# A change to a kernel

A Trainium2 kernel in Tile. Each change is traced through the code before it is run; then its result is given, and at the end why.

## The kernel

This version passes the check below. Parts that the changes do not touch are left out, as marked.

~~~python
from contextlib import ExitStack
import concourse.bass as bass
import concourse.tile as tile
from concourse import mybir
from concourse.masks import make_identity
from concourse._compat import with_exitstack
F32 = mybir.dt.float32
U8 = mybir.dt.uint8
I32 = mybir.dt.int32
AF = mybir.ActivationFunctionType
ALU = mybir.AluOpType
AX = mybir.AxisListType
P = 128
# ... lines 14 to 19 left out
def kernel_body(ctx: ExitStack, tc: tile.TileContext, a: dict, out: bass.AP):
    nc = tc.nc
    x, lat = a["x"], a["ctx_1024"]
    B, S, D = x.shape
    M = lat.shape[1]
    wq, wkv, wo = a["L0_xattn_Wq"], a["L0_xattn_Wkv"], a["L0_xattn_Wo"]
    INNER = wq.shape[1]
    DH = 64
    H = INNER // DH
    NC = D // P
    NI = INNER // P
    NT = S // P
    NK = NT + 1
    KEYS = S + M
    E = a["L0_ffn_router_w"].shape[1]
    RH = a["L0_ffn_routed_w1"].shape[2]
    NS, _, SH = a["L0_ffn_shared_w1"].shape
    NRC = RH // P
    NTT = B * NT
    TB = 512
    NTB = B * S // TB
    TPB = TB // P
    NL = 2 * NTT + E - 1
    const = ctx.enter_context(tc.tile_pool(name="const", bufs=1))
# ... lines 44 to 51 stand in the diff
    cs = [ac.tile([M, D], F32, name=f"c{b}") for b in range(B)]
    wkv_c = wkv.rearrange("(c p) f -> p c f", p=P)
    def load_x(b, g):
        nc.sync.dma_start(
            out=xs[b][:, 4 * g : 4 * g + 4, :],
            in_=x[b, 4 * g * P : (4 * g + 4) * P, :].rearrange("(t p) d -> p t d", p=P),
        )
    with tc.manual_schedule(engines={mybir.EngineType.SP}):
        load_x(0, 0)
        load_x(0, 1)
        for b in range(B):
# ... lines 63 to 67 left out
    nc.scalar.dma_start(out=wkv_sb[:, :, :INNER], in_=wkv_c[:, :, :INNER])
    nc.scalar.dma_start(out=wq_sb, in_=wq.rearrange("(c p) f -> p c f", p=P))
    nc.scalar.dma_start(out=wkv_sb[:, :, INNER:], in_=wkv_c[:, :, INNER:])
    def column(name):
        t = ac.tile([P, NC], F32, name=f"col_{name}")
# ... lines 73 to 75 left out
    def head_column(name):
        t = ac.tile([P, 1], F32, name=f"col_{name}")
# ... lines 78 to 110 left out
    nc.vector.tensor_scalar(out=upto, in0=tileno, scalar1=float(P), scalar2=None, op0=ALU.mult)
    mbias = []
    for b in range(B):
        m32 = ac.tile([P, M // 4], I32, name=f"m32_{b}")
        nc.gpsimd.dma_start(out=m32, in_=a["mask"][b].partition_broadcast(P))
        mb = ac.tile([P, M + KEYS], F32, name=f"mbias{b}")
        nc.gpsimd.memset(mb[:, M:KEYS], 0.0)
        for o in (0, KEYS):
            nc.vector.tensor_scalar(
                out=mb[:, o : o + M], in0=m32.bitcast(U8), scalar1=1.0, scalar2=MASKED,
                op0=ALU.subtract, op1=ALU.mult,
            )
        mbias.append(mb)
    dram = ctx.enter_context(tc.tile_pool(name="dram", bufs=1, space=bass.MemoryType.DRAM))
    sorted_x = dram.tile([(NL + 1) * P, D], F32, name="sorted_x")
    sorted_y = dram.tile([NL * P, D], F32, name="sorted_y")
    def zero_fill():
        for i in range(0, (NL + 1) * P, 4 * P):
            nc.sync.dma_start(
                out=sorted_x[i : i + 4 * P, :].rearrange("(p r) d -> p (r d)", p=P), in_=mbias[0][:, M:KEYS]
            )
    h2T = [keep.tile([P, NC, TB], F32, name=f"h2T{i}") for i in range(NTB)]
    h2 = dram.tile([NTT * P, D], F32, name="h2")
    logits = keep.tile([P, NTT, E], F32, name="logits")
    def power(pool, o, v, tag, op, const_):
        n = o.shape[1]
        t = pool.tile([P, NT], F32, tag=tag, name=tag)[: o.shape[0], :n]
        nc.vector.tensor_scalar(out=t, in0=v, scalar1=const_, scalar2=None, op0=op)
# ... lines 139 to 145 stand in the diff
        sm = at.enter_context(tc.tile_pool(name="sm", bufs=4))
        ps_tp = at.enter_context(tc.tile_pool(name="ps_tp", bufs=2, space=bass.MemoryType.PSUM))
        ps_po = at.enter_context(tc.tile_pool(name="ps_po", bufs=1, space=bass.MemoryType.PSUM))
        NB = 5
        SCW = NB * TB
        MID = 2 * TB
        def stats(v, mv):
            st = sm.tile([P, nc.vector.BN_STATS_DIM], F32, tag="st", name="st")[: v.shape[0], :]
            nc.vector.bn_stats(out=st, in_=v)
            nc.vector.bn_aggr(out=mv, in_=st)
        kc = kvp.tile([P, NI, 2, M], F32, name="kc")
        nc.gpsimd.memset(kc, 0.0)
        vc = kvp.tile([P, NI, 2, DH], F32, name="vc")
# ... lines 159 to 165 stand in the diff
                self.kind = next(gen, None)
            def run(self):
                self.kind = next(self.gen, None)
        def run_one(lanes, kinds):
            for lane in lanes:
                while lane and lane[0].kind is None:
                    lane.pop(0)
                if lane and lane[0].kind in kinds:
                    kind = lane[0].kind
                    lane[0].run()
                    return kind
            return None
        def normalized(b, xhT):
            xt, ct = xs[b], cs[b]
            HT = NT // 2
            yield ANY
            mv = [sm.tile([P, HT, 2], F32, name=f"mv{h}", bufs=2) for h in range(2)]
            r1 = [sm.tile([P, HT], F32, name=f"r1{h}", bufs=2) for h in range(2)]
            r2 = [sm.tile([P, HT], F32, name=f"r2{h}", bufs=2) for h in range(2)]
            def two_stats(h, i):
                stats(xt[:, h * HT + i, :], mv[h][:, i, :])
                yield ANY
                stats(xt[:, h * HT + i + 1, :], mv[h][:, i + 1, :])
            def first(h):
                power(sm, r1[h], mv[h][:, :, 1], "ve", ALU.add, LN_EPS)
            def second(h):
                v2 = sm.tile([P, HT], F32, name="v2", bufs=2)
                nc.vector.tensor_tensor(out=v2, in0=mv[h][:, :, 1], in1=r1[h], op=ALU.mult)
                nc.vector.tensor_tensor(out=v2, in0=v2, in1=r1[h], op=ALU.mult)
                power(sm, r2[h], v2, "ve", ALU.add, LN_EPS)
            yield from two_stats(0, 0)
            yield ANY
            yield from two_stats(0, 2)
            first(0)
            yield ANY
            yield from two_stats(1, 0)
            second(0)
            yield ANY
            yield from two_stats(1, 2)
            first(1)
            mvc = sm.tile([P, 2], F32, name="mvc")[:M, :]
            rc = sm.tile([P, 1], F32, name="rc")[:M, :]
            for h in range(2):
                yield ANY
                nc.vector.tensor_tensor(out=r2[h], in0=r2[h], in1=r1[h], op=ALU.mult)
                if h == 0:
                    second(1)
# ... lines 213 to 219 stand in the diff
                        )
                        xns.append(xn)
                    yield TP
                    pst = transposes_of("pst")
                    for k, xn in enumerate(xns):
                        for c in range(NC):
                            nc.tensor.transpose(pst[:, 2 * c + k, :], xn[:, c * P : (c + 1) * P], ident)
                    o = (h * HT + i) * P
                    for c in range(NC):
                        nc.scalar.activation(
                            xhT[:, c, o : o + 2 * P], pst[:, 2 * c : 2 * c + 2, :].rearrange("p t k -> p (t k)"),
                            AF.Identity, bias=llb[:, c : c + 1], scale=llw[:, c : c + 1],
                        )
                    yield ANY
                if h == 0:
                    yield HALF
# ... lines 236 to 242 stand in the diff
            yield TP
            psc = transposes_of("psc")[:, :NC, :M]
            for c in range(NC):
                nc.tensor.transpose(psc[:, c, :], cn[:, c * P : (c + 1) * P], ident[:M, :M])
            for c in range(NC):
                for o in (S, KEYS):
                    nc.scalar.activation(
                        xhT[:, c, o : o + M], psc[:, c, :], AF.Identity,
                        bias=lxb[:, c : c + 1], scale=lxw[:, c : c + 1],
                    )
        def project(pp, xhT, cols, w, w0):
            for c in range(NC):
                nc.tensor.matmul(
                    pp, xhT[:, c, cols], w[:, c, w0 : w0 + INNER], start=(c == 0), stop=(c == NC - 1)
                )
        def norms(pp):
            n = pp.shape[0]
            sq = wk.tile([P, INNER], F32, tag="sq", name="sq", bufs=1)[:n, :]
            nc.scalar.activation(sq, pp, AF.Square)
            ss = sm.tile([P, H], F32, name="ss")[:n, :]
            nc.vector.tensor_reduce(
                out=ss, in_=sq.rearrange("p (h d) -> p h d", d=DH), axis=AX.X, op=ALU.add
            )
            rn = sm.tile([P, H], F32, name="rn")[:n, :]
            power(sm, rn, ss, "se", ALU.max, L2_EPS * L2_EPS)
# ... lines 268 to 274 stand in the diff
                in1=rn.unsqueeze(2).to_broadcast([n, H, DH]),
                op=ALU.mult,
            )
            return nn
        def transposed(nn):
            n = nn.shape[0]
            pt = transposes_of("pt")[:, :, :n]
# ... lines 282 to 291 stand in the diff
            def normalize():
                for which, t, pp, rn in raw:
                    normed.append((which, t, l2_normed(pp, rn)))
                raw.clear()
            def turn(keep_):
                while len(normed) > keep_:
                    which, t, nn = normed.pop(0)
                    pt = transposed(nn)
                    if t == NT:
                        for r in range(2):
                            rows = slice(r * DH, (r + 1) * DH)
                            nc.vector.tensor_scalar(
                                out=kc[rows, :, r, :], in0=pt[rows, :, :], scalar1=ks[rows, :],
                                scalar2=None, op0=ALU.mult,
                            )
                    elif which == "k":
                        nc.vector.tensor_scalar(
                            out=kT[:, :, t * P : (t + 1) * P], in0=pt, scalar1=ks, scalar2=None, op0=ALU.mult
                        )
                    else:
                        nc.scalar.activation(
                            qT[:, :, t * P : (t + 1) * P], pt, AF.Identity, bias=0.0, scale=qs
                        )
            for t in range(NK):
                cols = slice(t * P, min((t + 1) * P, KEYS))
                n = cols.stop - cols.start
                for which in ("k", "q") if t < NT else ("k",):
                    pp = bank(n)
                    project(pp, xhT, cols, wkv_sb if which == "k" else wq_sb, 0)
# ... lines 321 to 326 stand in the diff
                    nc.scalar.copy(v[:, t, :], pv)
                else:
                    for r in range(2):
                        rows = slice(r * DH, (r + 1) * DH)
                        nc.scalar.copy(
                            vc[rows, :, r, :], pv[rows, :].rearrange("p (j r d) -> p j r d", r=2, d=DH)[:, :, r, :]
                        )
                between(t)
            normalize()
            turn(0)
            return kT, qT, v
        TG = 2
        GW = TG * P
        NG = NT // TG
        def attended(b, g, oT, sums):
            xt = xs[b][:, g * TG : (g + 1) * TG, :]
            both = [P, TG, D]
            yield LITTLE
            ri = sm.tile([P, TG, NI, 2], F32, name="ri", bufs=2)
            nc.vector.reciprocal(ri, sums)
            rw = wk.tile([P, TG, NI, P], F32, tag="rw", name="rw", bufs=1)
            nc.gpsimd.tensor_copy(
                rw.rearrange("p t j (r d) -> p (t j r) d", d=DH),
                ri.rearrange("p t j r -> p (t j r)").unsqueeze(2).to_broadcast([P, TG * H, DH]),
            )
            for i in range(TG):
                yield TP
                rt = transposes_of("rt")
                for j in range(NI):
                    nc.tensor.transpose(rt[:, j, :], rw[:, i, j, :], ident)
                rb = wk.tile([P, NI, P], F32, tag="rb", name="rb", bufs=1)
                nc.scalar.copy(rb, rt)
                dst = oT[:, :, i * P : (i + 1) * P]
                nc.gpsimd.tensor_tensor(out=dst, in0=dst, in1=rb, op=ALU.mult)
            yield PO
            y_ps = ps_po.tile([P, TB], F32, tag="po", name="y_ps")
            for i in range(TG):
                for c in range(NI):
                    nc.tensor.matmul(
                        y_ps[:, i * D : (i + 1) * D], oT[:, c, i * P : (i + 1) * P], wo_sb[:, c, :],
                        start=(c == 0), stop=(c == NI - 1),
                    )
            y = wk.tile(both, F32, tag="y", name="y", bufs=1)
            nc.scalar.copy(y.rearrange("p t d -> p (t d)"), y_ps)
            yield ANY
            mv = sm.tile([P, TG, 2], F32, name="mvo")
            for i in range(TG):
                stats(y[:, i, :], mv[:, i, :])
            r = sm.tile([P, TG], F32, name="ro")
            power(sm, r, mv[:, :, 1], "ve", ALU.add, LN_EPS)
            yield ANY
            for i in range(TG):
                nc.vector.tensor_scalar(
                    out=y[:, i, :], in0=y[:, i, :], scalar1=mv[:, i, 0:1], scalar2=r[:, i : i + 1],
                    op0=ALU.subtract, op1=ALU.mult,
                )
            nc.gpsimd.tensor_tensor(out=y, in0=y, in1=low.unsqueeze(1).to_broadcast(both), op=ALU.mult)
            nc.gpsimd.tensor_tensor(out=y, in0=y, in1=lob.unsqueeze(1).to_broadcast(both), op=ALU.add)
            nc.gpsimd.tensor_tensor(out=xt, in0=xt, in1=y, op=ALU.add)
            yield ANY
            mv2 = sm.tile([P, TG, 2], F32, name="mv2")
            for i in range(TG):
                stats(xt[:, i, :], mv2[:, i, :])
            r2 = sm.tile([P, TG], F32, name="r2b")
            power(sm, r2, mv2[:, :, 1], "ve", ALU.add, LN_EPS)
            yield ANY
# ... lines 393 to 399 stand in the diff
                )
                nc.sync.dma_start(out=h2[(b * NT + t) * P : (b * NT + t + 1) * P, :], in_=hn)
                hns.append(hn)
            yield TP
            ph = transposes_of("ph")
            for i, hn in enumerate(hns):
                for c in range(NC):
                    nc.tensor.transpose(ph[:, 2 * c + i, :], hn[:, c * P : (c + 1) * P], ident)
            g0 = b * NT + g * TG
            t0 = g0 % TPB
            hT = h2T[g0 // TPB][:, :, t0 * P : t0 * P + GW]
            nc.scalar.copy(hT, ph.rearrange("p (c t) k -> p c (t k)", c=NC))
            if g % 2 == 0:
                return
            yield TP
            pr = transposes_of("pr")
            for i in range(2 * TG):
                for c in range(NC):
                    nc.tensor.matmul(
                        pr[:, 0, i * E : (i + 1) * E], h2T[g0 // TPB][:, c, i * P : (i + 1) * P], rw_sb[:, c, :],
                        start=(c == 0), stop=(c == NC - 1),
                    )
            nc.vector.tensor_copy(
                logits[:, g0 - TG : g0 + TG, :].rearrange("p t e -> p (t e)"), pr[:, 0, : 2 * TG * E]
            )
        def attention(b, kT, qT, v, ps_sc, lanes):
            steps = [(g, j, i) for g in range(NG) for j in range(NI) for i in range(TG)]
            state = {}
            def scores(u, half):
                g, j, i = steps[u]
                t = g * TG + i
                q = qT[:, j, t * P : (t + 1) * P]
                if half == 0:
                    state["sc", u] = ps_sc.tile([P, SCW], F32, tag="sc", name="sc")
                sc = state["sc", u]
                for r in range(2):
                    rows = slice(r * DH, (r + 1) * DH)
# ... lines 437 to 445 left out
            def probs(u):
                g, j, i = steps[u]
                sc = state.pop(("sc", u))
                if i == 0 and j == 0:
                    state["sums", g] = sm.tile([P, TG, NI, 2], F32, name="sums", bufs=3)
# ... lines 451 to 463 left out
            def transpose_probs(u, r):
                g, j, i = steps[u]
                both = state["p", u]
                if r == 0 and i == 0:
                    state["pT", g, j] = big.tile([P, 2 * NT + 1, GW], F32, tag="big", name="pT")
                pT = state["pT", g, j]
                cols = slice(i * P, (i + 1) * P)
                p = both[:, r * (KEYS + M) : r * (KEYS + M) + S]
                for k in range(2):
                    tp = transposes_of("tp")
                    for c in range(4):
                        nc.tensor.transpose(tp[:, c, :], p[:, (4 * k + c) * P : (4 * k + c + 1) * P], ident)
                    dst = pT[:, r * NT + 4 * k : r * NT + 4 * k + 4, cols]
                    if r == 1:
                        nc.scalar.copy(dst, tp)
                    else:
                        nc.vector.tensor_copy(dst, tp)
            def transpose_context(u):
                g, j, i = steps[u]
                tp = transposes_of("tp")
                nc.tensor.transpose(tp[:, 0, :], state.pop(("p", u))[:, S : S + 2 * M], ident)
                nc.vector.tensor_copy(state["pT", g, j][:, 2 * NT, i * P : (i + 1) * P], tp[:, 0, :])
            def weighted(g, j, c):
                if c == 0:
                    state["po"] = ps_po.tile([P, TB], F32, tag="po", name="po")[:, :GW]
                po = state["po"]
                pT = state["pT", g, j]
                if c == NT:
                    nc.tensor.matmul(
                        po, vc[:, j, :, :].rearrange("p r d -> p (r d)"), pT[:, 2 * NT, :], start=False, stop=True
                    )
                else:
                    for r in range(2):
                        h = 2 * j + r
                        nc.tensor.matmul(
                            po[r * DH : (r + 1) * DH, :], v[:, c, h * DH : (h + 1) * DH],
                            pT[:, r * NT + c, :], start=(c == 0), stop=False,
                        )
                if c == NK - 1:
                    if j == 0:
                        state["oT"] = wk.tile([P, NI, GW], F32, tag="oT", name="oT")
# ... lines 505 to 596 stand in the diff
        def choose():
            score = logits
            nc.vector.tensor_scalar(
                out=score, in0=score, scalar1=-1.0, scalar2=87.0, op0=ALU.mult, op1=ALU.min
            )
            nc.scalar.activation(score, score, AF.Exp)
            nc.vector.tensor_scalar(out=score, in0=score, scalar1=1.0, scalar2=None, op0=ALU.add)
            nc.vector.reciprocal(score, score)
            sel = small(every, "sel", tag="t0")
            nc.vector.tensor_tensor(
                out=sel, in0=score, in1=ebias.unsqueeze(1).to_broadcast(every), op=ALU.add
            )
            best = small([P, NTT], "best")
            hot = [small(every, f"hot{k}") for k in range(2)]
            for k in range(2):
# ... lines 612 to 615 left out
                nc.vector.tensor_tensor(
                    out=hot[k], in0=hot[k], in1=revidx.unsqueeze(1).to_broadcast(every), op=ALU.mult
# ... lines 618 to 622 left out
                if k == 0:
                    nc.vector.scalar_tensor_tensor(
                        out=sel, in0=hot[0], scalar=-BIG, in1=sel, op0=ALU.mult, op1=ALU.add
                    )
            both = small(every, "both", tag="t1")
            nc.vector.tensor_tensor(out=both, in0=hot[0], in1=hot[1], op=ALU.add)
            return score, hot, both
        def place(score, hot, both):
# ... lines 631 to 653 left out
            tiles = small([P, E], "tiles")
# ... lines 655 to 665 left out
            past = small([1, NL, E], "past")
            nc.vector.tensor_tensor(
                out=past, in0=ends[:1, :].unsqueeze(1).to_broadcast([1, NL, E]),
                in1=tileno[:1, :].unsqueeze(2).to_broadcast([1, NL, E]), op=ALU.is_le,
            )
            expert = small([1, NL], "expert")
            nc.vector.tensor_reduce(out=expert, in_=past, axis=AX.X, op=ALU.add)
            nc.vector.tensor_scalar(
                out=expert, in0=expert, scalar1=float(E - 1), scalar2=None, op0=ALU.min
            )
            expert_i = small([1, NL], "expert_i", I32)
            nc.vector.tensor_copy(expert_i, expert)
            first = small([P, E], "first")
            nc.vector.tensor_tensor(out=first, in0=ends, in1=tiles, op=ALU.subtract)
            nc.vector.tensor_scalar(out=first, in0=first, scalar1=float(P), scalar2=None, op0=ALU.mult)
            row_ = small(every, "row_")
            nc.vector.tensor_tensor(out=row_, in0=cum, in1=before, op=ALU.add)
            nc.vector.tensor_tensor(out=row_, in0=row_, in1=total, op=ALU.subtract)
            nc.vector.tensor_tensor(
                out=row_, in0=row_, in1=first.unsqueeze(1).to_broadcast(every), op=ALU.add
            )
            rows, gate = [], []
            for k in range(2):
                picked = small(every, "picked", tag="t1")
                nc.vector.tensor_tensor(out=picked, in0=hot[k], in1=row_, op=ALU.mult)
                r = small([P, NTT], f"rows{k}")
                nc.vector.tensor_reduce(out=r, in_=picked, axis=AX.X, op=ALU.add)
                ri = small([P, NTT], f"rows_i{k}", I32)
                nc.vector.tensor_copy(ri, r)
                rows.append(ri)
            for k in range(2):
                nc.vector.tensor_tensor(out=hot[k], in0=hot[k], in1=score, op=ALU.mult)
                gt = small([P, NTT], f"gate{k}")
# ... lines 699 to 723 stand in the diff
                        po, gT[:, f, i * P : (i + 1) * P], sw3[:, f, :],
                        start=(f == 0), stop=(f == SH // P - 1),
# ... lines 726 to 736 stand in the diff
                        in_=hg, in_offset=None,
                    ).ins
                    for other in made:
                        tc.declare_no_dep(ins, other, reason="rows of different tokens or choices")
                    made.append(ins)
            return made
        def routed(expert_i, scattered):
            xT, hid, gTs, es = {}, {}, {}, {}
            def enter(j):
                xr = xp.tile([P, D], F32, name="xr")
                ins = nc.sync.dma_start(out=xr, in_=sorted_x[j * P : (j + 1) * P, :]).ins
                for other in scattered:
                    tc.add_manual_dep(ins, other.name, landed, reason="any of them may write its rows")
                pt = ps_t.tile([P, NC, P], F32, tag="pt", name="ptx")
                for c in range(NC):
                    nc.tensor.transpose(pt[:, c, :], xr[:, c * P : (c + 1) * P], ident)
                xT[j] = xp.tile([P, NC, P], F32, name="xT")
                nc.scalar.copy(xT[j], pt)
            def first(j):
                if j % 8 == 0:
                    n = min(8, NL - j)
                    _, vals = nc.values_load_multi_w_load_instructions(
                        expert_i[:1, j : j + n], engines=[mybir.EngineType.PE], min_val=0, max_val=E - 1,
                        skip_runtime_bounds_check_because="a count of at most E ends, cut at E - 1",
                    )
                    for i in range(n):
                        es[j + i] = vals[i]
                ph = ps_h.tile([P, 2, RH], F32, tag=f"ph{j % 2}", name="phr")
                w = rw12.rearrange("p c e i f -> p c (e i f)")
                for c in range(NC):
                    nc.tensor.matmul(
                        ph.rearrange("p i f -> p (i f)"), xT[j][:, c, :],
                        w[:, c, bass.ds(es[j] * (2 * RH), 2 * RH)],
                        start=(c == 0), stop=(c == NC - 1),
                    )
                sl = xp.tile([P, RH], F32, name="slr")
                nc.scalar.activation(sl, ph[:, 0, :], AF.Silu)
                hid[j] = xp.tile([P, RH], F32, name="hid")
                nc.vector.tensor_tensor(out=hid[j], in0=ph[:, 1, :], in1=sl, op=ALU.mult)
            def turn(j):
                pt = ps_t.tile([P, NRC, P], F32, tag="pt", name="ptg")
                for f in range(NRC):
                    nc.tensor.transpose(pt[:, f, :], hid[j][:, f * P : (f + 1) * P], ident)
                gTs[j] = xp.tile([P, NRC, P], F32, name="gTr")
                nc.vector.tensor_copy(gTs[j], pt)
            def second(j):
                po = ps_o.tile([P, D], F32, tag="po", name="por")
                w = rw3.rearrange("p c e d -> p c (e d)")
                for f in range(NRC):
                    nc.tensor.matmul(
                        po, gTs[j][:, f, :], w[:, f, bass.ds(es[j] * D, D)],
                        start=(f == 0), stop=(f == NRC - 1),
                    )
                y = yp.tile([P, D], F32, name="y")
                nc.scalar.copy(y, po)
                nc.sync.dma_start(out=sorted_y[j * P : (j + 1) * P, :], in_=y)
            for j in range(-2, NL + 1):
                if 0 <= j + 2 < NL:
                    enter(j + 2)
                if 0 <= j + 1 < NL:
                    first(j + 1)
                if 0 <= j < NL:
                    turn(j)
                if 0 <= j - 1 < NL:
                    second(j - 1)
# ... lines 802 to 808 stand in the diff
                )
                nc.vector.scalar_tensor_tensor(
                    out=xt, in0=y, scalar=gate[k][:, g : g + 1], in1=xt, op0=ALU.mult, op1=ALU.add
                )
        def store(g):
# ... lines 814 to 836 stand in the diff
    "L0_xattn_Wq", "L0_xattn_Wkv", "L0_xattn_q_scale", "L0_xattn_k_scale", "L0_xattn_Wo",
    "L0_xattn_ln_o_w", "L0_xattn_ln_o_b",
    "L0_ffn_router_w", "L0_ffn_expert_bias",
    "L0_ffn_shared_w1", "L0_ffn_shared_w2", "L0_ffn_shared_w3",
    "L0_ffn_routed_w1", "L0_ffn_routed_w2", "L0_ffn_routed_w3",
]
def kernel(**inputs):
    import numpy as _np
# ... lines 845 to 858 left out
    args["mask"] = args.pop("mask_BxS2_bk0")
# ... lines 860 to 864 left out
~~~

## The check

Each version is built for the chip and then run in the instruction-level simulator with its race detector on. The run must end, and the outputs must be finite and agree with the reference within bounds. A version can fail by a data race, a semaphore race, a deadlock, NaN or inf, wrong values, a read of memory that it has not written, or a refusal by the build. The simulator fills memory that was never written with NaN and refuses most reads of bytes that still belong to an earlier tile. Tile gives a tile its slot at its first write; tiles of one tag take their slots in the order in which the code first writes them, while other ready work may be reordered; a deadlock over slots is found when the kernel is built. The race detector takes semaphore waits and drains, with what follows from them, as order. Queue order serves between TensorE's matmuls and transposes, except in the row-tile case below; on another engine it does not order a compute instruction's write after an earlier compute instruction's read, whatever the distance. It also counts as data races, when nothing orders them, two engines on one PSUM bank and 32-partition quadrant, reads included; two matmuls from different row tiles of one tiling mode into one bank and quadrant; and two Pool instructions in which different Q7 cores both read or both write the same 16 partitions, the cores being counted from each operand's start partition. A wait on an engine's compute instruction covers its earlier compute instructions. Most reads of SBUF or PSUM bytes last written under another tensor's name are refused, padding included.

## Change 1, to the kernel above

~~~diff
--- before.py
+++ after.py
@@ -44,8 +44,10 @@
     keep = ctx.enter_context(tc.tile_pool(name="keep", bufs=1))
     at = ExitStack()
     ac = at.enter_context(tc.tile_pool(name="ac", bufs=1))
-    wkv_sb = ac.tile([P, NC, 2 * INNER], F32, name="wkv_sb")
-    wq_sb = ac.tile([P, NC, INNER], F32, name="wq_sb")
+    pj = ExitStack()
+    pw = pj.enter_context(tc.tile_pool(name="pw", bufs=1, side="right"))
+    wkv_sb = pw.tile([P, NC, 2 * INNER], F32, name="wkv_sb")
+    wq_sb = pw.tile([P, NC, INNER], F32, name="wq_sb")
     wo_sb = ac.tile([P, NI, D], F32, name="wo_sb")
     rw_sb = const.tile([P, NC, E], F32, name="rw_sb")
     xs = [keep.tile([P, NT, D], F32, name=f"x{b}") for b in range(B)]
@@ -139,7 +141,6 @@
         nc.gpsimd.tensor_tensor(out=o, in0=t, in1=neghalf[: o.shape[0], :n], op=ALU.pow)
     with at:
         kvp = at.enter_context(tc.tile_pool(name="kvp", bufs=1))
-        xp_ = at.enter_context(tc.tile_pool(name="xp_", bufs=1))
         big = at.enter_context(tc.tile_pool(name="big", bufs=2))
         prob = at.enter_context(tc.tile_pool(name="prob", bufs=2))
         wk = at.enter_context(tc.tile_pool(name="wk", bufs=2))
@@ -159,7 +160,7 @@
         nc.gpsimd.memset(vc, 0.0)
         def transposes_of(n):
             return ps_tp.tile([P, 4, P], F32, tag="tp", name=n)
-        ANY, LITTLE, TP, PO, HALF = "any", "little", "tp", "po", "half"
+        ANY, LITTLE, TP, PO, HALF, SHARED = "any", "little", "tp", "po", "half", "shared"
         class Pieces:
             def __init__(self, gen):
                 self.gen = gen
@@ -213,7 +214,7 @@
                 for i in range(0, HT, 2):
                     xns = []
                     for t in (i, i + 1):
-                        xn = wk.tile([P, D], F32, tag="hn", name="xn", bufs=3)
+                        xn = wk.tile([P, D], F32, tag="hn", name="xn", bufs=4)
                         nc.vector.tensor_scalar(
                             out=xn, in0=xt[:, h * HT + t, :], scalar1=mv[h][:, t, 0:1], scalar2=r2[h][:, t : t + 1],
                             op0=ALU.subtract, op1=ALU.mult,
@@ -236,7 +237,7 @@
             stats(ct, mvc)
             power(sm, rc, mvc[:, 1:2], "ve", ALU.add, LN_EPS)
             yield ANY
-            cn = wk.tile([P, D], F32, tag="hn", name="cn", bufs=3)[:M, :]
+            cn = wk.tile([P, D], F32, tag="hn", name="cn", bufs=4)[:M, :]
             nc.vector.tensor_scalar(
                 out=cn, in0=ct, scalar1=mvc[:, 0:1], scalar2=rc, op0=ALU.subtract, op1=ALU.mult
             )
@@ -268,7 +269,7 @@
             return rn
         def l2_normed(pp, rn):
             n = pp.shape[0]
-            nn = wk.tile([P, INNER], F32, tag="nn", name="nn", bufs=3)[:n, :]
+            nn = pw.tile([P, INNER], F32, tag="nn", name="nn", bufs=3)[:n, :]
             nc.vector.tensor_tensor(
                 out=nn.rearrange("p (h d) -> p h d", d=DH),
                 in0=pp.rearrange("p (h d) -> p h d", d=DH),
@@ -282,10 +283,10 @@
             for c in range(NI):
                 nc.tensor.transpose(pt[:, c, :], nn[:, c * P : (c + 1) * P], ident[:n, :n])
             return pt
-        def projections(xhT, ps_pp, between):
+        def projections(xhT, ps_pp, between, before_v):
             kT = kvp.tile([P, NI, S], F32, name="kT")
             qT = kvp.tile([P, NI, S], F32, name="qT")
-            v = kvp.tile([P, NT, INNER], F32, name="v")
+            v = None
             def bank(n):
                 return ps_pp.tile([P, INNER], F32, tag="pp", name="pp")[:n, :]
             raw, normed = [], []
@@ -321,6 +322,10 @@
                     normalize()
                     raw.append((which, t, pp, norms(pp)))
                     turn(1)
+                    if v is None:
+                        before_v(which)
+                if v is None:
+                    v = kvp.tile([P, NT, INNER], F32, name="v")
                 pv = bank(P)
                 project(pv, xhT, slice(t * P, (t + 1) * P), wkv_sb, INNER)
                 if t < NT:
@@ -393,7 +398,7 @@
             hns = []
             for i in range(TG):
                 t = g * TG + i
-                hn = wk.tile([P, D], F32, tag="hn", name="hn", bufs=3)
+                hn = wk.tile([P, D], F32, tag="hn", name="hn", bufs=4)
                 nc.vector.tensor_scalar(
                     out=hn, in0=xt[:, i, :], scalar1=mv2[:, i, 0:1], scalar2=r2[:, i : i + 1],
                     op0=ALU.subtract, op1=ALU.mult,
@@ -505,92 +510,138 @@
                     nc.vector.tensor_copy(state["oT"][:, j, :], po)
                     del state["pT", g, j]
             n = len(steps)
+            def values(u):
+                g, j = divmod(u // TG - 1, NI)
+                half = (NK + 1) // 2
+                for c in range(0, half) if u % TG == 0 else range(half, NK):
+                    weighted(g, j, c)
+                if u % TG == TG - 1 and j == NI - 1:
+                    lanes[0].append(Pieces(attended(b, g, state.pop("oT"), state.pop(("sums", g)))))
             scores(0, 0)
             scores(0, 1)
             probs(0)
-            for u in range(n + TG):
-                if u < n:
-                    transpose_probs(u, 0)
+            for u in range(n):
+                transpose_probs(u, 0)
                 if u + 1 < n:
                     scores(u + 1, 0)
                     scores(u + 1, 1)
                 done = run_one(lanes[:1], (ANY, LITTLE, TP) if u % TG else (ANY, LITTLE, TP, PO))
                 if done not in (TP, PO):
-                    run_one(lanes[1:], (TP,))
-                if u < n:
-                    transpose_probs(u, 1)
+                    run_one(lanes[1:2], (TP,))
+                transpose_probs(u, 1)
                 if u + 1 < n:
                     probs(u + 1)
-                w = u // TG - 1
-                if w >= 0:
-                    g, j = divmod(w, NI)
-                    half = (NK + 1) // 2
-                    for c in range(0, half) if u % TG == 0 else range(half, NK):
-                        weighted(g, j, c)
-                run_one(lanes[:1], (LITTLE,)) or run_one(lanes[1:], (ANY, HALF))
-                if u < n:
-                    transpose_context(u)
-                if w >= 0 and u % TG == TG - 1 and j == NI - 1:
-                    lanes[0].append(Pieces(attended(b, g, state.pop("oT"), state.pop(("sums", g)))))
+                if u >= TG:
+                    values(u)
+                run_one(lanes[:1], (LITTLE,)) or run_one(lanes[1:2], (ANY, HALF))
+                transpose_context(u)
                 if u == 2 * NI * TG and b == 0:
                     zero_fill()
-        every_kind = (ANY, LITTLE, TP, PO, HALF)
+            def rest():
+                yield PO
+                for u in range(n, n + TG):
+                    values(u)
+                    yield HALF
+            lanes[0].insert(0, Pieces(rest()))
+        every_kind = (ANY, LITTLE, TP, PO, HALF, SHARED)
         ordered = {
             mybir.EngineType.PE, mybir.EngineType.DVE, mybir.EngineType.Activation,
             mybir.EngineType.Pool, mybir.EngineType.SP,
         }
+        def expert(tb, half, gT):
+            rows = slice(half * GW, (half + 1) * GW)
+            for f in range(SH // P):
+                yield SHARED
+                ph = ps_sh.tile([P, 2, GW], F32, tag="ph", name="ph", bufs=3)
+                for i in range(2):
+                    for c in range(NC):
+                        nc.tensor.matmul(
+                            ph[:, i, :], sw12[:, c, i, f * P : (f + 1) * P], h2T[tb][:, c, rows],
+                            start=(c == 0), stop=(c == NC - 1),
+                        )
+                sl = wk.tile([P, INNER], F32, tag="sq", name="sl", bufs=1)[:, :GW]
+                nc.scalar.activation(sl, ph[:, 0, :], AF.Silu)
+                nc.vector.tensor_tensor(out=gT[:, f, :], in0=ph[:, 1, :], in1=sl, op=ALU.mult)
+            for i in range(TG):
+                yield SHARED
+                po = ps_sh.tile([P, D], F32, tag="po2", name="po2", bufs=2)
+                for f in range(SH // P):
+                    nc.tensor.matmul(
+                        po, gT[:, f, i * P : (i + 1) * P], sw3[:, f, :],
+                        start=(f == 0), stop=(f == SH // P - 1),
+                    )
+                g = tb * TPB + half * TG + i
+                xt = xs[g // NT][:, g % NT, :]
+                nc.vector.tensor_tensor(out=xt, in0=po, in1=xt, op=ALU.add)
         with tc.manual_schedule(engines=ordered):
-            lanes = [[], []]
+            lanes = [[], [], []]
             for b in range(B):
                 if b == 0:
-                    xhT = xp_.tile([P, NC, KEYS + M], F32, name="xhT")
+                    xhT = pw.tile([P, NC, KEYS + M], F32, name="xhT")
                     norm = Pieces(normalized(0, xhT))
                     while norm.kind != HALF:
                         norm.run()
                     lanes[1].append(norm)
-                with tc.tile_pool(name="ps_pp", bufs=NB, space=bass.MemoryType.PSUM) as ps_pp:
+                with tc.tile_pool(name="ps_pp", bufs=NB, space=bass.MemoryType.PSUM, reuse_waits="tile") as ps_pp:
                     def between(t):
-                        for _ in range(4 if b == 0 else 1):
-                            run_one(lanes, every_kind)
-                    kT, qT, v = projections(xhT, ps_pp, between)
-                while run_one(lanes[1:], every_kind):
+                        for _ in range(4 if b == 0 else 2):
+                            run_one(lanes[:2], every_kind)
+                    def before_v(which):
+                        for _ in range(0 if b == 0 else 1 if which == "k" else 2):
+                            run_one(lanes[:1], every_kind)
+                    kT, qT, v = projections(xhT, ps_pp, between, before_v)
+                while run_one(lanes[1:2], every_kind):
                     pass
                 if b + 1 < B:
-                    xhT = xp_.tile([P, NC, KEYS + M], F32, name="xhT")
+                    xhT = pw.tile([P, NC, KEYS + M], F32, name="xhT")
                     lanes[1].append(Pieces(normalized(b + 1, xhT)))
-                with tc.tile_pool(name="ps_sc", bufs=1, space=bass.MemoryType.PSUM) as ps_sc:
+                else:
+                    pj.close()
+                    sw = ctx.enter_context(tc.tile_pool(name="sw", bufs=1, side="right", reuse_waits="tile"))
+                    sw12 = sw.tile([P, NC, 2, SH], F32, name="sw12")
+                    sw3 = sw.tile([P, SH // P, D], F32, name="sw3")
+                    for i, n in enumerate(("w1", "w2")):
+                        for c in range(NC):
+                            nc.sync.dma_start(
+                                out=sw12[:, c, i, :], in_=a[f"L0_ffn_shared_{n}"][0, c * P : (c + 1) * P, :]
+                            )
+                    nc.sync.dma_start(out=sw3, in_=a["L0_ffn_shared_w3"][0].rearrange("(c p) f -> p c f", p=P))
+                with tc.tile_pool(name="ps_sc", bufs=1, space=bass.MemoryType.PSUM, reuse_waits="tile") as ps_sc:
                     attention(b, kT, qT, v, ps_sc, lanes)
-                while run_one(lanes if b == B - 1 else lanes[1:], every_kind):
+                while run_one(lanes[1:2], every_kind):
+                    pass
+            with tc.tile_pool(name="ps_sh", bufs=1, space=bass.MemoryType.PSUM, reuse_waits="tile") as ps_sh:
+                for half in range(2):
+                    gT = prob.tile([P, 2 * KEYS], F32, tag="p", name="gT_")[:, : SH // P * GW]
+                    lanes[2].append(Pieces(expert(0, half, gT.rearrange("p (f t) -> p f t", t=GW))))
+                while run_one(lanes[:1], every_kind):
+                    run_one(lanes[2:], every_kind)
+                while run_one(lanes[2:], every_kind):
                     pass
     with ExitStack() as ff:
-        wr = ff.enter_context(tc.tile_pool(name="wr", bufs=1))
-        hp = ff.enter_context(tc.tile_pool(name="hp", bufs=1))
-        rp = ff.enter_context(tc.tile_pool(name="rp", bufs=1))
-        xp = ff.enter_context(tc.tile_pool(name="xp", bufs=3))
-        yp = ff.enter_context(tc.tile_pool(name="yp", bufs=3))
-        ps_h = ff.enter_context(tc.tile_pool(name="ps_h", bufs=2, space=bass.MemoryType.PSUM))
-        ps_o = ff.enter_context(tc.tile_pool(name="ps_o", bufs=2, space=bass.MemoryType.PSUM))
-        ps_t = ff.enter_context(tc.tile_pool(name="ps_t", bufs=2, space=bass.MemoryType.PSUM))
-        sw12 = wr.tile([P, NC, 2, SH], F32, name="sw12")
-        sw3 = wr.tile([P, SH // P, D], F32, name="sw3")
-        for i, n in enumerate(("w1", "w2")):
-            for c in range(NC):
-                nc.sync.dma_start(out=sw12[:, c, i, :], in_=a[f"L0_ffn_shared_{n}"][0, c * P : (c + 1) * P, :])
-        nc.sync.dma_start(out=sw3, in_=a["L0_ffn_shared_w3"][0].rearrange("(c p) f -> p c f", p=P))
+        wr = ff.enter_context(tc.tile_pool(name="wr", bufs=1, reuse_waits="tile"))
+        hp = ff.enter_context(tc.tile_pool(name="hp", bufs=1, reuse_waits="tile"))
+        rp = ff.enter_context(tc.tile_pool(name="rp", bufs=1, reuse_waits="tile"))
+        xp = ff.enter_context(tc.tile_pool(name="xp", bufs=3, reuse_waits="tile"))
+        yp = ff.enter_context(tc.tile_pool(name="yp", bufs=3, reuse_waits="tile"))
+        ps_h = ff.enter_context(tc.tile_pool(name="ps_h", bufs=2, space=bass.MemoryType.PSUM, reuse_waits="tile"))
+        ps_o = ff.enter_context(tc.tile_pool(name="ps_o", bufs=2, space=bass.MemoryType.PSUM, reuse_waits="tile"))
+        ps_t = ff.enter_context(tc.tile_pool(name="ps_t", bufs=2, space=bass.MemoryType.PSUM, reuse_waits="tile"))
         rw12 = wr.tile([P, NC, E, 2, RH], F32, name="rw12")
         rw3 = wr.tile([P, NRC, E, D], F32, name="rw3")
-        for e0 in range(0, E, E // 2):
-            es = slice(e0, e0 + E // 2)
+        def load_experts(half):
+            es = slice(half * E // 2, (half + 1) * E // 2)
             for c in range(NC):
                 rows = slice(c * P, (c + 1) * P)
                 for i, n in enumerate(("w1", "w2")):
-                    nc.scalar.dma_start(
+                    nc.sync.dma_start(
                         out=rw12[:, c, es, i, :], in_=a[f"L0_ffn_routed_{n}"][es, rows, :].rearrange("e p f -> p e f")
                     )
-                nc.scalar.dma_start(
+                nc.sync.dma_start(
                     out=rw3[:, c, es, :], in_=a["L0_ffn_routed_w3"][es, rows, :].rearrange("e p f -> p e f")
                 )
         every = [P, NTT, E]
+        HB = TB // 2
         landed = mybir.DependencyInfo(mybir.DependencyClass.Sync, mybir.DependencyReason.DATA)
         def small(shape, name, dtype=F32, tag=""):
             return rp.tile(shape, dtype, name=name, tag=tag or name)
@@ -699,25 +750,23 @@
                 nc.vector.tensor_reduce(out=gt, in_=hot[k], axis=AX.X, op=ALU.add)
                 gate.append(gt)
             return expert_i, rows, gate
-        def shared_hidden(tb):
-            gT = hp.tile([P, SH // P, TB], F32, name="gT")
+        def shared_hidden(tb, half):
+            gT = hp.tile([P, SH // P, HB], F32, name="gT")
             for f in range(SH // P):
-                ph = []
+                ph = ps_h.tile([P, 2, HB], F32, tag=f"ph{f % 2}", name="ph")
                 for i in range(2):
-                    pi = ps_h.tile([P, TB], F32, tag=f"ph{i}", name=f"ph{i}")
                     for c in range(NC):
                         nc.tensor.matmul(
-                            pi, sw12[:, c, i, f * P : (f + 1) * P], h2T[tb][:, c, :],
-                            start=(c == 0), stop=(c == NC - 1),
+                            ph[:, i, :], sw12[:, c, i, f * P : (f + 1) * P],
+                            h2T[tb][:, c, half * HB : (half + 1) * HB], start=(c == 0), stop=(c == NC - 1),
                         )
-                    ph.append(pi)
-                sl = yp.tile([P, TB], F32, name="sl", bufs=2)
-                nc.scalar.activation(sl, ph[0], AF.Silu)
-                nc.vector.tensor_tensor(out=gT[:, f, :], in0=ph[1], in1=sl, op=ALU.mult)
+                sl = yp.tile([P, HB], F32, name="sl", bufs=2)
+                nc.scalar.activation(sl, ph[:, 0, :], AF.Silu)
+                nc.vector.tensor_tensor(out=gT[:, f, :], in0=ph[:, 1, :], in1=sl, op=ALU.mult)
             return gT
-        def shared_out(tb, gT):
-            for i in range(TPB):
-                g = tb * TPB + i
+        def shared_out(tb, half, gT):
+            for i in range(HB // P):
+                g = tb * TPB + half * HB // P + i
                 po = ps_o.tile([P, D], F32, tag="po", name="po2")
                 for f in range(SH // P):
                     nc.tensor.matmul(
@@ -726,11 +775,16 @@
                     )
                 xt = xs[g // NT][:, g % NT, :]
                 nc.vector.tensor_tensor(out=xt, in0=po, in1=xt, op=ALU.add)
-        def scatter(rows):
+        def load_tokens():
+            hgs = []
+            for g in range(NTT):
+                hgs.append(yp.tile([P, D], F32, tag="yg", name="hg", bufs=12))
+                nc.sync.dma_start(out=hgs[g], in_=h2[g * P : (g + 1) * P, :])
+            return hgs
+        def scatter(hgs, rows):
             made = []
             for g in range(NTT):
-                hg = yp.tile([P, D], F32, tag="yg", name="hg")
-                nc.sync.dma_start(out=hg, in_=h2[g * P : (g + 1) * P, :])
+                hg = hgs[g]
                 for k in range(2):
                     ins = nc.gpsimd.indirect_dma_start(
                         out=sorted_x[:, :], out_offset=bass.IndirectOffsetOnAxis(ap=rows[k][:, g : g + 1], axis=0),
@@ -802,7 +856,7 @@
         def gather(rows, gate, g):
             xt = xs[g // NT][:, g % NT, :]
             for k in range(2):
-                y = yp.tile([P, D], F32, name="yg")
+                y = yp.tile([P, D], F32, tag="yg", name="yg", bufs=12)
                 nc.gpsimd.indirect_dma_start(
                     out=y, out_offset=None, in_=sorted_y[:, :],
                     in_offset=bass.IndirectOffsetOnAxis(ap=rows[k][:, g : g + 1], axis=0),
@@ -814,23 +868,29 @@
             nc.sync.dma_start(
                 out=out[g // NT, (g % NT) * P : (g % NT + 1) * P, :], in_=xs[g // NT][:, g % NT, :]
             )
-        with tc.manual_schedule(engines={mybir.EngineType.PE}):
+        with tc.manual_schedule(engines={mybir.EngineType.PE, mybir.EngineType.SP}):
+            load_experts(0)
+            hgs = load_tokens()
+            load_experts(1)
             marks = choose()
-            gT = shared_hidden(0)
+            gT = shared_hidden(1, 0)
             expert_i, rows, gate = place(*marks)
-            scattered = scatter(rows)
-            shared_out(0, gT)
-            for tb in range(1, NTB // 2):
-                shared_out(tb, shared_hidden(tb))
+            scattered = scatter(hgs, rows)
+            shared_out(1, 0, gT)
+            shared_out(1, 1, shared_hidden(1, 1))
+            for tb in range(2, NTB - 1):
+                for half in range(2):
+                    shared_out(tb, half, shared_hidden(tb, half))
             routed(expert_i, scattered)
+            last = NTB - 1
             for g in range(NTT):
                 gather(rows, gate, g)
-            for g in range(NTT // 2):
+            for g in range(last * TPB):
                 store(g)
-            for tb in range(NTB // 2, NTB):
-                shared_out(tb, shared_hidden(tb))
-                for i in range(TPB):
-                    store(tb * TPB + i)
+            for half in range(2):
+                shared_out(last, half, shared_hidden(last, half))
+                for i in range(HB // P):
+                    store(last * TPB + half * HB // P + i)
 _INS = [
     "x", "ctx_1024", "mask_BxS2_bk0",
     "L0_xattn_ln_x_w", "L0_xattn_ln_x_b", "L0_xattn_ln_l_w", "L0_xattn_ln_l_b",
~~~

### Trace

1. Hunks in order.
- `wkv_sb`, `wq_sb` move from `ac` to `pw`, a right-side pool in `pj`. Pool `xp_` goes.
- Kind `SHARED` is added. Tag "hn" goes from 3 to 4 bufs at all three sites.
- `nn` and `xhT` move to `pw`. `v` is created late, after a `before_v` callback.
- The `attention` tail moves into generator `rest()`, put at the front of `lanes[0]`. `expert` is new, with banks from `ps_sh`, `gT_` under tag "p" and `sl` under tag "sq".
- `pj.close()` runs at the last b; `sw12` and `sw3` then go to right pool `sw`.
- FFN: routed weights load on SP, hidden work goes in halves of `HB`, tokens are loaded up front (tag "yg", 12 bufs), and SP is ordered as well as PE.

2. Sizes. `y_ps` holds TG·D in TB=512, so D=256 and NC=2. Four-slot transposes filling `kT` give NI=4, INNER=512. `two_stats` covers 4 tiles per half, so NT=8, S=1024. The 2·M context columns fill 128, so M=64, KEYS=1088, NK=9. B is not printed; B=2 fits the space (NTT=16, NTB=4).

3. Does `rest()` cover the removed trips? The loop has n = 4·4·2 = 32 steps. `values(u)` for u=2..31 gives w = u//2-1 = 0..14. The generator runs u=32 and 33, both w=15, which is g=3, j=3. The first takes c=0..4 and the second c=5..8, then appends `attended` for g=3. Nothing is dropped or doubled.

4. `v` has one slot in `kvp`. Are b=0's reads of `v` issued before b=1 writes it? `Pieces` advances `rest` to its first PO. In b=1, t=0, `before_v("k")` makes one run, giving `values(32)`. `before_v("q")` makes two: `values(33)`, then exhaustion. `v` is still None through both. Only then comes `v = kvp.tile(...)`, so the old tile's last reader, on ordered PE, precedes the new first write, a copy on ScalarE. `insert(0, ...)` matters: a half-finished g=2 `attended` could otherwise have taken those three runs. The count is exact.

5. `ps_po` has one slot. Can `y_ps` fall between the halves of a `po` accumulation? In the loop PO is offered only at even u, before `values(u)`. In the tail `rest` stays at index 0 between its two runs, so no `attended` piece cuts in. `pT` for (3,3) is alive, and b=1's first new `pT` comes in its attention. The `oT` of g=3 was made at j=0. `vc` is rewritten only at t=8 of b=1, after `values(33)`. `kT` and `qT` are not read by `weighted`.

6. `attended` is now appended before the LITTLE slot. Its first piece reads `sums`, written by `probs` for steps of g, all of them earlier. `rw` (one buf) is consumed in the next two pieces, and lane 0 is sequential.

7. "hn": lane 1 may hold two `xn` across `yield TP` while lane 0 holds two `hn`. That is four held at once, and four slots exist. `cn` replaces a pair and holds one. No wait on a later instruction arises.

8. `pj.close()` at b=1. Who still touches `pw`? `wkv_sb`, `wq_sb`, `xhT` and `nn` are used by `projections` and `normalized`. Both are finished: `projections` ends with `normalize()` and `turn(0)`, and `while run_one(lanes[1:2], every_kind)` empties lane 1. `rest` touches none of them, and `attended` uses `wo_sb`, still in `ac`. For b=0 the second `xhT` follows all reads of the first in code. The `sw` DMAs overlay this region; `reuse_waits="tile"` is a builder option whose name indicates finer waits against earlier occupants, and its printed use shows no unordered access.

9. Space. Attention phase, bytes per partition: keep 33792; ac about 17536; pw 8192+4096+9216+6144=27648; kvp 53248; big 34816; prob 17408; wk 22528. The sum is 206976 of about 212992, before `const` and `sm`. `const` and part of `sm` are in lines left out, so the total cannot be formed. Against the passing version the only growth is one 1024-byte `hn` slot, the rest being moves between pools. `sw` holds 16384+8192 at SH=1024, under the 27648 freed. The FFN phase holds about 96 KiB of routed weights plus 12 KiB of "yg".

10. PSUM: tp 2 + po 1 + five = 8. In `ps_sh`, `ph` [P,2,256] fp32 is one bank ×3 and `po2` is ×2, five in all. In the FFN, 2 tags × 2 + 2 + 2 = 8. Two groups share a `ph` bank, and `start` of the second clears the first's bits. The Trainium skill says only bits are cleared, never data, and group i=0 is complete by then, so both halves are right.

11. `expert(0, half)`. `h2T[0]` covers b=0 tiles 0..3, written long before. `gT_` is two tiles on the two "p" slots; the last `p` is popped by `transpose_context(31)`. Width SH//P·256 = 2048 fits in 2176. `sl` is written then read inside one piece. Updates to `xs[0]` tiles 0..3 follow their attention work. Each DVE add takes one PSUM operand, which is legal.

12. Coverage of `shared_*`: tb=0 in `expert`, (1,0) and (1,1) explicitly, `range(2, 3)` gives tb=2, and last=3. `hp` has one `gT`: `shared_out(1,0)` precedes `shared_hidden(1,1)`. Stores are 0..11, then 12..15 after their own adds. No tile is missed.

13. Sixteen `hg` tiles on twelve slots, with SP in fixed order, looks like a deadlock. The load for g=12 waits until both scatters of g=0 finish. SP holds `load_experts(1)` and all `xr` loads behind it. Does scatter 0 need any of those? It needs `hgs[0]` (loaded), `rows` from `place`, and the zero fill issued on SP in b=0. `place` needs `logits` and constants in the printed part; PE in front of it runs `shared_hidden(1,0)`, needing `sw12` and `h2T[1]`, both earlier. Pool is not manually ordered here, and the scatters precede the gathers in tag "yg". So scatter 0 runs, slots free, and g=12..15 load. The chain ends.

14. Routed loop on SP: `xr` for j+2 needs the transposes of j-1, earlier on PE. The `sorted_y` store of j-1 needs only its own copy. Gathers depend on the `sorted_y` stores. There is no cycle. The `landed` dependencies on the scatters are unchanged.

15. Weighing. The riskiest accesses are b=1's write of `v` over b=0's tile, closed by `run_one(lanes[:1], every_kind)` in `before_v` (1+2 runs), and the twelve-slot token load, closed by scatters that need nothing behind it on SP. What remains open is the tight SBUF sum with 1 KiB of growth and the option `reuse_waits`. The forecast is a pass.

Verdict before the run: it passes the check (chance of passing: 80 in 100).

### Result

The version passed the check. It also gave the right result on a Trainium2 chip.

## Why change 1 passed

A near version deadlocked:

~~~text
DeadlockException: Deadlock detected!
Tile xn_1662 (needed by I-1663, InstTensorScalarPtr from kernel.py::218) is waiting for a slot of tag 'hn' of pool 'wk' (bufs=3); all of that tag's slots are held by hn_1617, hn_1620, xn_1660.
Tile tp_1685 (needed by I-1686, InstMatmult from kernel.py::480) is waiting for a slot of tag 'tp' (without tag= or offset=, a tile's tag is its name) of pool 'ps_tp' (bufs=2); all of that tag's slots are held by tp_1664, tp_1679.
If the tiles on a line above must be live at the same time, raise bufs= for their tag or give some of them another tag.
  line 921, in kernel: with _tile.TileContext(nc) as tc:
~~~

From that version to this one:

~~~diff
--- before.py
+++ after.py
@@ -215,5 +215,5 @@
                     xns = []
                     for t in (i, i + 1):
-                        xn = wk.tile([P, D], F32, tag="hn", name="xn", bufs=3)
+                        xn = wk.tile([P, D], F32, tag="hn", name="xn", bufs=4)
                         nc.vector.tensor_scalar(
                             out=xn, in0=xt[:, h * HT + t, :], scalar1=mv[h][:, t, 0:1], scalar2=r2[h][:, t : t + 1],
@@ -238,5 +238,5 @@
             power(sm, rc, mvc[:, 1:2], "ve", ALU.add, LN_EPS)
             yield ANY
-            cn = wk.tile([P, D], F32, tag="hn", name="cn", bufs=3)[:M, :]
+            cn = wk.tile([P, D], F32, tag="hn", name="cn", bufs=4)[:M, :]
             nc.vector.tensor_scalar(
                 out=cn, in0=ct, scalar1=mvc[:, 0:1], scalar2=rc, op0=ALU.subtract, op1=ALU.mult
@@ -399,5 +399,5 @@
             for i in range(TG):
                 t = g * TG + i
-                hn = wk.tile([P, D], F32, tag="hn", name="hn", bufs=3)
+                hn = wk.tile([P, D], F32, tag="hn", name="hn", bufs=4)
                 nc.vector.tensor_scalar(
                     out=hn, in0=xt[:, i, :], scalar1=mv2[:, i, 0:1], scalar2=r2[:, i : i + 1],
~~~

The place closest to breaking is tag `"hn"`. A lane-0 piece of `attended` writes two `hn` and stops at `yield TP` before the `ph` transposes that read them. Lane 1 may then run a piece of `normalized` that writes two `xn` before its own `yield TP`. Each lane is sequential, so four tiles is the most that can be live, and `bufs=4` holds them.

The near version differs in that count. Its message shows the three slots held by `hn_1617`, `hn_1620` and `xn_1660`, while `xn_1662` waits. DVE and PE are in manual order. The lane-1 piece that writes `xn_1662` runs just before `transpose_context(u)` and the next `transpose_probs(u, 0)`, so its DVE write stands ahead of the `nc.vector.tensor_copy` calls that would empty `tp_1664` and `tp_1679`. On PE, the transpose into `tp_1685` (line 480, in `transpose_probs`) waits for one of those slots and stands ahead of the `ph` transposes, which come only with a later lane-0 piece and which the `hn` tiles need before they are free. That closes the cycle. With a fourth slot `xn_1662` need not wait for either `hn` tile to be released.

The deciding rule is the slot rule of the check and the message: tiles live together under one tag need that many `bufs`. The order comes from `tc.manual_schedule(engines=ordered)` in the code.

The trace in hindsight. Step 7 decided it: two `xn` plus two `hn`, "four held at once, and four slots exist", is what the near version's message confirms. Step 15 then left this tag out of its riskiest places. Recounted: w=15 for u=32 and 33, three runs in `before_v`, 27648 bytes in `pw`, sum 206976. Steps 2, 9 and 12 rest on values not printed (B, E, SH, RH) and part of `ac`; step 13 on the left-out lines of `place`; step 8 guesses at `reuse_waits`. The pass settles the doubts over SBUF space and the twelve-slot token load as built, and the chip run also gave the right result.

To carry over. When interleaved generators share one tile tag under a manual engine order, add up the tiles each can hold across a yield and compare the sum with `bufs`; a shortfall can close a cycle through another tag's slots.
